# A change to a kernel

A Trainium2 kernel in Tile. Each change is traced through the code before it is run; then its result is given, and at the end why.

## The inputs

The reference program's inputs, by name, type and shape:

~~~text
x: float32 [3125, 256]
src: int32 [103125]
dst: int32 [103125]
edge_attr_2: float32 [103125, 2]
edge_type_16: int32 [103125]
L0_gnn_W_forward: float32 [64, 256]
L0_gnn_W_reverse: float32 [64, 256]
L0_gnn_attn_forward: float32 [1, 4, 64]
L1_gnn_W_self: float32 [256, 256]
L1_gnn_W_neigh: float32 [256, 256]
L2_gnn_Wf: float32 [16, 256, 256]
L2_gnn_Wb: float32 [16, 256, 256]
L2_gnn_loop_weight: float32 [256, 256]
L2_gnn_forward_bias: float32 [256]
L2_gnn_backward_bias: float32 [256]
L2_gnn_self_bias: float32 [256]
L3_gnn_W_P_w: float32 [256, 128]
L3_gnn_W_P_b: float32 [128]
L3_gnn_W_pos: float32 [1, 128]
L3_gnn_q1: float32 [128, 128]
L3_gnn_k1: float32 [128, 128]
L3_gnn_v1: float32 [128, 128]
L3_gnn_ln1_s: float32 [128]
L3_gnn_ln1_b: float32 [128]
L3_gnn_q2: float32 [128, 128]
L3_gnn_k2: float32 [128, 128]
L3_gnn_v2: float32 [128, 128]
L3_gnn_ln2_s: float32 [128]
L3_gnn_ln2_b: float32 [128]
L3_gnn_inv_w: float32 [128, 256]
L3_gnn_inv_b: float32 [256]
~~~

## The kernel

This version passes the check below. Parts that the changes do not touch are left out, as marked.

~~~python
from contextlib import ExitStack
import concourse.bass as bass
import concourse.tile as tile
from concourse import mybir
from concourse._compat import with_exitstack
from concourse.masks import make_identity
F32 = mybir.dt.float32
F32R = mybir.dt.float32r
F16 = mybir.dt.float16
I32 = mybir.dt.int32
AF = mybir.ActivationFunctionType
OP = mybir.AluOpType
AX = mybir.AxisListType
PSUM = bass.MemoryType.PSUM
DRAM = bass.MemoryType.DRAM
N = 3125
E = 103125
NB = 25
BN = 125
CAPC = 34
CAP = CAPC * 128
HI = 39
# ... lines 23 to 25 left out
class Gnn:
    def __init__(self, ctx, tc, a):
# ... lines 28 to 30 left out
        self.dram = ctx.enter_context(tc.tile_pool(name="dram", bufs=1, space=DRAM))
    def consts(self):
# ... lines 33 to 51 left out
        self.TS = self.keep.tile([128, NB, HI], F16, name="TS")
        self.TD = self.keep.tile([128, NB, HI], F16, name="TD")
# ... lines 54 to 56 left out
    def starts(self):
        nc, tc = self.nc, self.tc
        with tc.tile_pool(name="st", bufs=1) as p, tc.tile_pool(name="stp", bufs=1, space=PSUM) as pp:
# ... lines 60 to 63 left out
            nc.sync.dma_start(d[0:124, 825:826],
                              bass.AP(tensor=dst.tensor, offset=dst.offset + 825, ap=[[825, 124], [1, 1]]))
# ... lines 66 to 80 left out
            st = p.tile([1, 25], F32, name="st")
            nc.vector.tensor_scalar(st, tot[:, 0:25], float(E - CAP), None, op0=OP.min)
            self.st_i = self.keep.tile([1, 25], I32, name="st_i")
            nc.vector.tensor_copy(self.st_i, st)
# ... lines 85 to 90 left out
            nc.vector.tensor_scalar(self.flags[:, 0:1], bad, 0.0, None, op0=OP.is_equal)
    def table0(self):
        nc, tc, a = self.nc, self.tc, self.a
        self.T0 = self.dram.tile([N, 136], F32, name="T0")
        with tc.tile_pool(name="t0", bufs=1) as p, tc.tile_pool(name="t0w", bufs=3) as q, \
                tc.tile_pool(name="t0p", bufs=2, space=PSUM) as pp:
# ... lines 97 to 105 left out
            at = p.tile([4, 64], F32, name="at")
            nc.scalar.dma_start(at, a["L0_gnn_attn_forward"].rearrange("o h f -> (o h) f"))
            pt = pp.tile([64, 4], F32, name="pt")
            nc.tensor.transpose(pt, at, self.ident[0:4, 0:4])
# ... lines 110 to 112 left out
                pw = pp.tile([128, 136], F32, name="pw")
# ... lines 114 to 124 left out
                po = pp.tile([BN, 136], F32, name="po")
# ... lines 126 to 133 left out
    def layer0(self):
# ... lines 135 to 138 left out
        with ctx:
# ... lines 140 to 142 left out
            pr = ctx.enter_context(tc.tile_pool(name="l0r", bufs=2))
# ... lines 144 to 146 left out
            pq = ctx.enter_context(tc.tile_pool(name="l0q", bufs=1, space=PSUM))
# ... lines 148 to 153 left out
            for b in range(NB):
# ... lines 155 to 159 left out
                nc.sync.dma_start(si, a["src"][bass.ds(r, CAP)].rearrange("(p c) -> p c", c=CAPC))
                nc.sync.dma_start(di, a["dst"][bass.ds(r, CAP)].rearrange("(p c) -> p c", c=CAPC))
                nc.sync.dma_start(ti, a["edge_type_16"][bass.ds(r, CAP)].rearrange("(p c) -> p c", c=CAPC))
                nc.sync.dma_start(da, a["edge_attr_2"][bass.ds(r, CAP)].rearrange("(p c) t -> p c t", c=CAPC))
                G = pg.tile([128, CAPC, 136], F32, name="G")
                for c in range(CAPC):
                    nc.gpsimd.indirect_dma_start(out=G[:, c, :], out_offset=None, in_=self.T0[:, :],
                                                 in_offset=bass.IndirectOffsetOnAxis(ap=si[:, c:c + 1], axis=0))
# ... lines 168 to 173 left out
                self.bucket(b, si, ti, dl, v, pw, pb, pq, CNT)
# ... lines 175 to 188 left out
                pt = pq.tile([4, 128], F32, name="pt")
# ... lines 190 to 194 left out
                pc = pq.tile([128, 4], F32, name="pc")
# ... lines 196 to 202 left out
                for c0, n in sub:
                    R = pr.tile([128, 9, 261], F32, name="R")
                    OH = pr.tile([128, 9, BN], F32, name="OH")
                    m = pr.tile([128, 9, 64], F32, name="m")
                    t = pr.tile([128, 9, 64], F32, name="t")
# ... lines 208 to 217 left out
                    nc.vector.tensor_tensor(OH[:, 0:n], bc(self.iota[:, 0:BN].unsqueeze(1), [128, n, BN]),
                                            bc(dl[:, c0:c0 + n].unsqueeze(2), [128, n, BN]), op=OP.is_equal)
# ... lines 220 to 224 left out
    def bucket(self, b, si, ti, dl, v, pw, pb, pq, CNT):
# ... lines 226 to 245 left out
        nc.vector.tensor_tensor(OH, bc(self.iotah[:, 0:NB].unsqueeze(2), [128, NB, C]),
                                bc(qm[:, :].unsqueeze(1), [128, NB, C]), op=OP.is_equal)
# ... lines 248 to 250 left out
        pc = pq.tile([128, 2, NB], F32, name="pcn")
# ... lines 252 to 267 left out
        nc.vector.tensor_scalar(thr, q, float(b), 128.0, op0=OP.is_equal, op1=OP.mult)
# ... lines 269 to 297 left out
        nc.vector.tensor_tensor(OL, bc(self.iotah[:, 0:128].unsqueeze(1), [128, C, 128]),
                                bc(loh[:, :].unsqueeze(2), [128, C, 128]), op=OP.is_equal)
        OHH = pb.tile([128, C, 3, HI], F16, name="OHH")
        nc.vector.tensor_tensor(OHH[:, :, 2], bc(self.iotah[:, 0:HI].unsqueeze(1), [128, C, HI]),
                                bc(hih[:, :].unsqueeze(2), [128, C, HI]), op=OP.is_equal)
        for j, pv in enumerate((p1, p2)):
            nc.vector.tensor_tensor(OHH[:, :, j], OHH[:, :, 2], bc(pv[:, :].unsqueeze(2), [128, C, HI]), op=OP.mult)
        ps = pq.tile([128, 2, HI], F32, name="psb")
# ... lines 306 to 309 left out
    def layernorm(self, x, b0, n, eps, p, newton=False):
        nc = self.nc
        st = p.tile([128, n, 6], F32, name="ln_st")
        mv = p.tile([128, n, 2], F32, name="ln_mv")
        for i in range(n):
            nc.vector.bn_stats(st[0:BN, i], x[0:BN, b0 + i])
            nc.vector.bn_aggr(mv[0:BN, i], st[0:BN, i])
        rs = p.tile([128, n], F32, name="ln_rs")
        if newton:
# ... lines 319 to 325 left out
            for _ in range(3):
# ... lines 327 to 355 left out
    def tiles_fit(self, CNT, po):
# ... lines 357 to 367 left out
        nc.vector.tensor_scalar(self.flags[:, 1:2], bad, 0.0, None, op0=OP.is_equal)
def decode(self):
    nc, tc = self.nc, self.tc
    self.TL = self.keep.tile([128, NB, HI], F16, name="TL")
    self.TT = self.keep2.tile([128, NB, HI], F16, name="TT")
    with tc.tile_pool(name="dec", bufs=1) as p:
        d = p.tile([128, NB, HI], F32, name="d")
        ti = p.tile([128, NB, HI], I32, name="ti")
        tf = p.tile([128, NB, HI], F32, name="tf")
# ... lines 377 to 380 left out
        f = p.tile([128, NB, HI], F32, name="f")
# ... lines 382 to 387 left out
def layer1(self):
    nc, tc, a = self.nc, self.tc, self.a
    ctx = ExitStack()
    with ctx:
        po = ctx.enter_context(tc.tile_pool(name="l1o", bufs=1))
        pw = ctx.enter_context(tc.tile_pool(name="l1w", bufs=3))
# ... lines 394 to 397 left out
        with tc.tile_pool(name="l1p", bufs=2, space=PSUM) as pp:
            for b in range(NB):
# ... lines 400 to 415 left out
                for _ in range(4):
# ... lines 417 to 419 left out
                nc.vector.scalar_tensor_tensor(h, wk, -3e38, h, op0=OP.is_equal, op1=OP.mult)
# ... lines 421 to 425 left out
        with tc.tile_pool(name="l1q", bufs=3, space=PSUM) as pp, \
                tc.tile_pool(name="l1r", bufs=2, space=PSUM) as pr:
            for b in range(NB):
                OD = pw.tile([128, HI, BN], F16, name="OD")
                nc.vector.tensor_tensor(OD, bc(self.iotah[:, 1:1 + BN].unsqueeze(1), [128, HI, BN]),
                                        bc(self.TL[:, b].unsqueeze(2), [128, HI, BN]), op=OP.is_equal)
                OS = pw.tile([128, 26, BN], F16, name="OS")
                nc.vector.tensor_tensor(OS, bc(self.iotah[:, 1:1 + BN].unsqueeze(1), [128, 26, BN]),
                                        bc(self.TS[:, b, 0:26].unsqueeze(2), [128, 26, BN]), op=OP.is_equal)
                OP_ = pw.tile([128, 13, 250], F16, name="OP_")
                nc.vector.tensor_tensor(OP_, bc(self.iotah[:, 1:251].unsqueeze(1), [128, 13, 250]),
                                        bc(self.TS[:, b, 26:39].unsqueeze(2), [128, 13, 250]), op=OP.is_equal)
# ... lines 438 to 449 left out
                ps = pr.tile([BN, D], F32, name="ps")
# ... lines 451 to 459 left out
class L12:
    def __init__(self, g):
        self.g, self.nc, self.tc, self.a = g, g.nc, g.tc, g.a
    def phase1(self, W, emit):
        g, nc, tc = self.g, self.nc, self.tc
        with tc.tile_pool(name="l1p", bufs=2, space=PSUM) as pp, tc.tile_pool(name="l1w1", bufs=2) as pw:
            for b in range(NB):
# ... lines 467 to 481 left out
                for _ in range(4):
# ... lines 483 to 485 left out
                nc.vector.scalar_tensor_tensor(h, wk, -3e38, h, op0=OP.is_equal, op1=OP.mult)
# ... lines 487 to 498 left out
    def run(self):
        g, nc, tc, a = self.g, self.nc, self.tc, self.a
        ctx = ExitStack()
        with ctx:
            acc_pool = ctx.enter_context(tc.tile_pool(name="l2acc", bufs=1))
            self.ACC = acc_pool.tile([128, NB, 257], F32, name="ACC2")
            self.Yf = g.dram.tile([16 * N, 512], F16, name="Yf")
            c1 = ExitStack()
            with c1:
# ... lines 508 to 511 left out
                with tc.tile_pool(name="l1wt", bufs=2) as pt:
# ... lines 513 to 520 left out
                    self.WF = g.dram.tile([8, 128, 2 * 2 * 2 * D], F16, name="WF")
# ... lines 522 to 527 left out
    def consts2(self, po):
# ... lines 529 to 538 left out
        for i, n in enumerate(("L2_gnn_forward_bias", "L2_gnn_backward_bias", "L2_gnn_self_bias")):
            ap = a[n]
            nc.sync.dma_start(B3[:, i], bass.AP(tensor=ap.tensor, offset=ap.offset, ap=[[0, 128], [1, D]]))
        self.B3 = B3
        self.IDX = g.keep2.tile([128, NB, HI], I32, name="IDX")
        t = po.tile([128, NB, HI], F32, name="idxt")
        nc.vector.scalar_tensor_tensor(t, g.TT, float(BN), g.TL, op0=OP.mult, op1=OP.add)
        nc.vector.tensor_scalar(self.IDX, t, -1.0, 0.0, op0=OP.add, op1=OP.max)
    def l1_l2b(self, po, pw, H, Wb):
        g, nc, tc, a = self.g, self.nc, self.tc, self.a
        ctx = ExitStack()
        with ctx:
            with tc.tile_pool(name="c2", bufs=1) as pc:
# ... lines 552 to 557 left out
            pq = ctx.enter_context(tc.tile_pool(name="pq", bufs=1, space=PSUM))
# ... lines 559 to 563 left out
            def onehot(b):
                B = Blk()
# ... lines 566 to 568 left out
                def od(h0, n):
                    t = poh.tile([128, 13, 128], F16, name="OD", bufs=4)
                    nc.vector.tensor_tensor(t[:, 0:n], bc(iot, [128, n, 128]),
                                            bc(g.TL[:, b, h0:h0 + n].unsqueeze(2), [128, n, 128]), op=OP.is_equal)
                    for i in range(n):
                        B.OD[h0 + i] = t[:, i]
                def os(h0):
                    t = poh.tile([128, 13, 128], F16, name="OS", bufs=4)
                    nc.vector.tensor_tensor(t, bc(iot, [128, 13, 128]),
                                            bc(g.TS[:, b, h0:h0 + 13].unsqueeze(2), [128, 13, 128]), op=OP.is_equal)
                    for i in range(13):
                        B.OS[h0 + i] = t[:, i]
                def oq(h0, n):
                    t = poh.tile([128, 7, 256], F16, name="OQ", bufs=4)
                    nc.vector.tensor_tensor(t[:, 0:n], bc(g.iotah[:, 1:257].unsqueeze(1), [128, n, 256]),
                                            bc(g.TS[:, b, 26 + h0:26 + h0 + n].unsqueeze(2), [128, n, 256]),
                                            op=OP.is_equal)
# ... lines 586 to 601 left out
            def prepare(b, hold):
                B = onehot(b)
                hold.append(B)
                yield
                ps = pq.tile([128, D], F32, name="ps1")
                for k0 in range(0, NB, 4):
                    n = min(4, NB - k0)
                    pa = pp.tile([128, 4, 128], F32, name="pa")
                    for i in range(n):
                        pr = parts(B, k0 + i)
                        for q, (o, hi) in enumerate(pr):
                            nc.tensor.matmul(pa[:, i], o, B.OD[hi], start=q == 0, stop=q == len(pr) - 1)
# ... lines 614 to 625 left out
                px = pq.tile([128, 2, 128], F32, name="px2")
# ... lines 627 to 634 left out
                B.Yb = g.dram.tile([16 * BN, 512], F16, name=f"Yb{b}")
# ... lines 636 to 646 left out
                pl = pq.tile([128, D], F32, name="ps1")
# ... lines 648 to 653 left out
            for _ in prepare(0, hold):
                pass
            for b in range(NB):
                B = hold.pop(0)
                nxt = prepare(b + 1, hold) if b + 1 < NB else iter(())
                for j in range(13):
                    ks = [k for k in (j, j + 13) if k < NB]
                    his = ks + ([25] if b in ks else []) + [26 + j]
# ... lines 662 to 664 left out
                    for i, hi in enumerate(his):
                        nc.gpsimd.indirect_dma_start(
                            out=t2[:, i, 0:512], out_offset=None, in_=B.Yb[:, :],
                            in_offset=bass.IndirectOffsetOnAxis(ap=self.IDX[:, b, hi:hi + 1], axis=0))
                        G[hi] = t2[:, i]
                    for _ in range(2):
                        next(nxt, None)
                    for k in ks:
                        pk = pp.tile([128, 257], F32, name="pk")
                        pr = parts(B, k)
                        for q, (o, hi) in enumerate(pr):
                            nc.tensor.matmul(pk, o, G[hi][:, 256:513], start=q == 0, stop=False)
                            nc.tensor.matmul(pk[:, 0:256], o, G[hi][:, 0:256], start=False, stop=q == len(pr) - 1)
                        nc.vector.tensor_tensor(self.ACC[0:BN, k], pk[0:BN], self.ACC[0:BN, k], op=OP.add)
                for _ in nxt:
# ... lines 680 to 693 left out
    def fold(self):
        g, nc, tc = self.g, self.nc, self.tc
        with tc.tile_pool(name="fold", bufs=1) as pw:
# ... lines 697 to 709 left out
    def forward(self, b, pl, pgf, pacc, pw, pull):
# ... lines 711 to 716 left out
        for t, n in ((si, "src"), (di, "dst"), (ti, "edge_type_16")):
            nc.sync.dma_start(t, a[n][bass.ds(r, CAP)].rearrange("(p c) -> p c", c=CAPC))
# ... lines 719 to 721 left out
        nc.vector.tensor_scalar(dl, di, float(-BN * b), None, op0=OP.add)
        dh = pl.tile([128, CAPC], F16, name="dh")
        nc.vector.tensor_scalar(dh, dl, -1.0, 300.0, op0=OP.max, op1=OP.min)
        acc = pacc.tile([128, D], F32, name="accf")
        for h0 in range(0, CAPC, 5):
            n = min(5, CAPC - h0)
            G = pgf.tile([128, 5, 512], F16, name="Gf")
            OH = pgf.tile([128, 5, 128], F16, name="OHf")
            nc.vector.tensor_tensor(OH[:, 0:n], bc(g.iotah[:, 0:128].unsqueeze(1), [128, n, 128]),
                                    bc(dh[:, h0:h0 + n].unsqueeze(2), [128, n, 128]), op=OP.is_equal)
            for i in range(n):
                nc.gpsimd.indirect_dma_start(
                    out=G[:, i], out_offset=None, in_=self.Yf[:, :],
                    in_offset=bass.IndirectOffsetOnAxis(ap=ix[:, h0 + i:h0 + i + 1], axis=0))
            pull()
            for i in range(n):
                for s in range(2):
                    nc.tensor.matmul(acc, OH[:, i], G[:, i, 256 * s:256 * s + 256],
                                     start=h0 + i == 0 and s == 0, stop=h0 + i == CAPC - 1 and s == 1)
        nc.vector.scalar_tensor_tensor(xb, acc[0:BN], self.invi[0:BN, b:b + 1], xb, op0=OP.mult, op1=OP.add)
        g.layernorm(g.X, b, 1, 1e-5, pw, newton=True)
class L3:
    def __init__(self, g):
        self.g, self.nc, self.tc, self.a = g, g.nc, g.tc, g.a
    def rows(self):
        g, nc, tc = self.g, self.nc, self.tc
        self.TR = g.dram.tile([2, NB, HI * 128], F16, name="TR")
        with tc.tile_pool(name="tr", bufs=2) as p, tc.tile_pool(name="trp", bufs=2, space=PSUM) as pp:
            idh = p.tile([128, 128], F16, name="idh", bufs=1)
            nc.vector.tensor_copy(idh, g.ident)
            for i, T in enumerate((g.TL, g.TS)):
                for b0 in range(0, NB, 5):
                    s = p.tile([HI, 5, 128], F16, name="trs")
                    for b in range(b0, b0 + 5):
                        t = pp.tile([HI, 128], F16, name="trt")
                        nc.tensor.transpose(t, T[:, b], idh)
                        nc.scalar.activation(s[:, b - b0], t, AF.Copy)
                    nc.sync.dma_start(self.TR[i, b0:b0 + 5].rearrange("b (h l) -> h b l", h=HI), s)
    def setup(self, po):
        g, nc, a = self.g, self.nc, self.a
        self.EMB = po.tile([128, NB, 128], F32, name="EMB")
        nc.vector.memset(self.EMB[96:128], 0.0)
        self.ACC3 = po.tile([128, NB, 136], F32, name="ACC3")
        self.WP = po.tile([128, 2, 128], F32, name="WP")
        nc.sync.dma_start(self.WP, a["L3_gnn_W_P_w"].rearrange("(k p) o -> p k o", p=128))
        self.WQ = po.tile([128, 2, 384], F32, name="WQ")
        for l in range(2):
            for i, n in enumerate("kvq"):
                nc.sync.dma_start(self.WQ[:, l, 128 * i:128 * i + 128], a[f"L3_gnn_{n}{l + 1}"])
        self.WI = po.tile([128, D], F32, name="WI")
        nc.sync.dma_start(self.WI, a["L3_gnn_inv_w"])
        self.BP = po.tile([128, 5, 128], F32, name="BP")
        self.BI = po.tile([128, D], F32, name="BI")
        def row(dst, ap, n):
            nc.scalar.dma_start(dst, bass.AP(tensor=ap.tensor, offset=ap.offset, ap=[[0, 128], [1, n]]))
        for i, n in enumerate(("ln1_s", "ln1_b", "ln2_s", "ln2_b", "W_P_b")):
            row(self.BP[:, i], a["L3_gnn_" + n], 128)
        wp = po.tile([128, 128], F32, name="wpos")
        row(wp, a["L3_gnn_W_pos"], 128)
        nc.vector.tensor_tensor(self.BP[:, 4], self.BP[:, 4], wp, op=OP.add)
        row(self.BI, a["L3_gnn_inv_b"], D)
    def setup_fast(self, po, pk):
        g, nc = self.g, self.nc
        self.KVQ, self.KV, self.Q, self.count = [], [], [], 0
# ... lines 786 to 791 stand in the diff
        self.heads = po.tile([128, 8], F32, name="heads")
        nc.vector.tensor_reduce(self.heads, g.ident[:, :].rearrange("p (h d) -> p h d", h=8), AX.X, OP.add)
        self.zero = po.tile([1, 272], F16, name="zero")
        nc.vector.memset(self.zero, 0.0)
    def tables(self, po):
        l = len(self.Q)
        T = po.tile([128, NB, 2, 384], F16, name=f"KVQ{l}")
        self.KVQ.append(T)
        self.KV.append(T)
        self.Q.append(T[:, :, :, 256:384])
    def embed(self, b, pw, pp):
        g, nc = self.g, self.nc
        px = pp.tile([128, 2, 128], F32, name="po")
        for k in range(2):
            nc.tensor.transpose(px[:, k], g.X[:, b, 128 * k:128 * k + 128], g.ident)
        xf = pw.tile([128, 2, 128], F32, name="xf3")
        nc.scalar.activation(xf, px, AF.Copy)
        pe = pp.tile([128, 384], F32, name="po")
        for k in range(2):
            nc.tensor.matmul(pe[:, 0:128], xf[:, k], self.WP[:, k], start=k == 0, stop=k == 1)
        nc.vector.tensor_tensor(self.EMB[0:BN, b], pe[0:BN, 0:128], self.BP[0:BN, 4], op=OP.add)
    def qkv_psum(self, l, b, pw, pp):
        g, nc = self.g, self.nc
        px = pp.tile([128, 384], F32, name="po")
        nc.tensor.transpose(px[:, 0:128], self.EMB[:, b], g.ident)
        ef = pw.tile([128, 128], F32, name="ef")
        nc.scalar.activation(ef, px[:, 0:128], AF.Copy)
        pe = pp.tile([128, 384], F32, name="po")
        nc.tensor.matmul(pe, ef, self.WQ[:, l], start=True, stop=True)
        return pe
    def qkv(self, l, b, pw, pp):
        nc = self.nc
        pe = self.qkv_psum(l, b, pw, pp)
        T = self.KVQ[l]
        nc.scalar.activation(T[:, b, 0], pe, AF.Copy)
        nc.vector.tensor_tensor(T[:, b, 1], pe, T[:, b, 0], op=OP.subtract)
    def spans(self, chunks):
        at = [db * HI + hi for db, hi, _ in chunks]
        out, i = [], 0
        while i < len(at):
            n = 1
            if i + 1 < len(at) and at[i + 1] > at[i]:
                st = at[i + 1] - at[i]
                while i + n < len(at) and at[i + n] - at[i + n - 1] == st:
                    n += 1
            else:
                st = 1
            out.append((i, n, at[i], st))
            i += n
        return out
    def stage0(self, l, J, pools):
        g, nc = self.g, self.nc
# ... lines 844 to 862 stand in the diff
                iu = [i for i in range(n) if u < len(chunks[i][2])]
# ... lines 864 to 870 stand in the diff
                            i1 += 1
                        nc.scalar.activation(OS[:, i0:i1, 128 * u:128 * u + 128], po[:, i0:i1], AF.Copy)
        else:
            for i0, m, at, st in self.spans(chunks):
                w = 256 if any(two[i0:i0 + m]) else 128
                ts = g.TS[:, :, :].rearrange("p b h -> p (b h)")[:, at:at + (m - 1) * st + 1:st]
                nc.vector.tensor_tensor(OS[:, i0:i0 + m, 0:w], bc(g.iotah[:, 1:1 + w].unsqueeze(1), [128, m, w]),
                                        bc(ts.unsqueeze(2), [128, m, w]), op=OP.is_equal)
        pq = pp.tile([128, 4, 128], F32, name="pq")
        pk = pp.tile([128, 4, 128], F32, name="pk")
        if J.red == "pe":
            i = 0
            while i < n:
                sbs, m = chunks[i][2], 1
                while i + m < n and chunks[i + m][2] == sbs:
# ... lines 886 to 907 stand in the diff
        J.pr = pw.tile([128, 4, 128], F32, name="pr", bufs=self.nb["pr"])
        if J.red == "pool":
            ks = pw.tile([128, 4, 128], F32, name="ks", bufs=self.nb["ks"])
            nc.scalar.activation(ks[:, 0:n], pk[:, 0:n], AF.Copy)
            nc.gpsimd.tensor_tensor(J.pr[:, 0:n], ks[:, 0:n], qs[:, 0:n], op=OP.mult)
        else:
            nc.vector.tensor_tensor(J.pr[:, 0:n], pk[:, 0:n], qs[:, 0:n], op=OP.mult)
    def stage1(self, l, J, pools):
        nc = self.nc
        pw, pp = pools
        n = J.n
        at = J.at = pw.tile([128, 4, 8], F32, name="at")
        if J.red == "pe":
            sc = pp.tile([128, 4, 8], F32, name="ps")
            for i in range(n):
                nc.tensor.matmul(sc[:, i], J.pr[:, i], self.heads, start=True, stop=True)
        else:
            sc = pw.tile([128, 4, 8], F32, name="sc")
            nc.vector.tensor_reduce(sc[:, 0:n], J.pr[:, 0:n].rearrange("p c (h d) -> p c h d", h=8), AX.X, OP.add)
        nc.vector.tensor_scalar(at[:, 0:n], sc[:, 0:n], 10.0, -10.0, op0=OP.min, op1=OP.max)
    def stage1b(self, l, J, pools):
        nc = self.nc
        pw, pp = pools
        n = J.n
# ... lines 932 to 938 stand in the diff
        nc.vector.tensor_tensor(R[:, 0:n, 0:128].rearrange("p c (h d) -> p c h d", h=8),
                                pv[:, 0:n].rearrange("p c (h d) -> p c h d", h=8),
                                bc(R[:, 0:n, 128:136].unsqueeze(3), [128, n, 8, 16]), op=OP.mult)
        if J.agg != "f32":
            S = J.S = pw.tile([128, 4, 2, 136], F32R, name="S3", bufs=self.nb["S3"])
            nc.scalar.activation(S[:, 0:n, 0], R[:, 0:n], AF.Copy)
            (nc.gpsimd if J.agg == "pool" else nc.vector).tensor_tensor(S[:, 0:n, 1], R[:, 0:n], S[:, 0:n, 0],
                                                                        op=OP.subtract)
    def stage2(self, J, accs):
        nc = self.nc
        for i, (db, hi, sbs) in enumerate(J.chunks):
            for u, sb in enumerate(sbs):
                ap, last = accs(i, sb)
                if J.agg == "f32":
                    nc.tensor.matmul(ap[:, 0:136], J.OS[:, i, 128 * u:128 * u + 128], J.R[:, i], start=False, stop=last)
                else:
                    nc.tensor.matmul(ap, J.OS[:, i, 128 * u:128 * u + 128],
                                     J.S[:, i].rearrange("p t w -> p (t w)"), start=False, stop=last)
    def jobs(self, l, groups, pools, pa, flush, style):
        class Job:
            pass
        flat = [(c, gi) for gi, (ch, _) in enumerate(groups) for c in ch]
        left = [{k: sum(k in c[2] for c in ch) for k in ks} for ch, ks in groups]
        pcs = {}
        def last(J):
            def accs(i, sb):
                gi = J.part[i][1]
                if (gi, sb) not in pcs:
                    pcs[gi, sb] = pa.tile([128, 272], F32, name=f"pc{groups[gi][1].index(sb)}")
                    self.nc.tensor.matmul(pcs[gi, sb], self.zero[:, 0:128], self.zero, start=True, stop=False)
                left[gi][sb] -= 1
                return pcs[gi, sb], left[gi][sb] == 0
            self.stage2(J, accs)
            for gi in sorted({gi for _, gi in J.part}):
                if not any(left[gi].values()):
                    flush(groups[gi], [pcs.pop((gi, k)) for k in groups[gi][1]], pa)
        js = []
        for i0 in range(0, len(flat), 4):
            J = Job()
            J.part = flat[i0:i0 + 4]
            J.chunks = [c for c, _ in J.part]
            js.append(J)
        m = len(js)
        for i in range(m + 3):
            if i >= 3:
                last(js[i - 3])
            if 2 <= i <= m + 1:
                self.stage1b(l, js[i - 2], pools)
            if 1 <= i <= m:
                self.stage1(l, js[i - 1], pools)
            if i < m:
                js[i].os, js[i].red, js[i].agg = style(self.count, js[i])
                self.count += 1
                self.stage0(l, js[i], pools)
            yield 1
    def step_groups(self, j):
        pair = [[k for k in (i, i + 13) if k < NB] for i in range(13)]
        new, out = pair[j], []
        for i in range(j + 1):
            ks = pair[i]
            dbs = new if i < j else [k for p in pair[:j + 1] for k in p]
            dbs = sorted(dbs)
            ch = [(db, k, [k]) for k in ks for db in dbs]
            if i == j:
                ch += [(k, 25, [k]) for k in ks]
            out.append((ch + [(db, 26 + i, ks) for db in dbs], ks))
        return out
    def finish(self, l, k0, n, pw, eng=None):
# ... lines 1007 to 1016 left out
        eng.tensor_tensor(e, S[:, :, 0:128], e, op=OP.add)
        yield 1
        yield from self.ln(e, n, 1e-6, pw)
        eng.tensor_tensor(e, e, bc(self.BP[0:BN, 2 * l:2 * l + 1], [BN, n, 128]), op=OP.mult)
        eng.tensor_tensor(e, e, bc(self.BP[0:BN, 2 * l + 1:2 * l + 2], [BN, n, 128]), op=OP.add)
        yield 1
    def ln(self, x, n, eps, p):
        nc = self.nc
        st = p.tile([BN, n, 6], F32, name="ln_st")
        mv = p.tile([BN, n, 2], F32, name="ln_mv")
        for i in range(n):
            nc.vector.bn_stats(st[:, i], x[:, i])
        for i in range(n):
            nc.vector.bn_aggr(mv[:, i], st[:, i])
        y = p.tile([BN, n], F32, name="ln_rs")
        v = p.tile([BN, n], F32, name="ln_v")
        t = p.tile([BN, n], F32, name="ln_t")
        nc.vector.tensor_scalar(v, mv[:, :, 1], eps, None, op0=OP.add)
        nc.vector.tensor_scalar(y[:, :].bitcast(I32), v[:, :].bitcast(I32), 1, None, op0=OP.logical_shift_right)
        nc.vector.tensor_scalar(y[:, :].bitcast(I32), y[:, :].bitcast(I32), -1.0, float(0x5F3759DF), op0=OP.mult,
                                op1=OP.add)
        yield 1
        for _ in range(3):
            nc.vector.tensor_tensor(t, y, y, op=OP.mult)
            nc.vector.scalar_tensor_tensor(t, t, -0.5, v, op0=OP.mult, op1=OP.mult)
            nc.vector.scalar_tensor_tensor(y, t, 1.5, y, op0=OP.add, op1=OP.mult)
            yield 1
        nc.vector.scalar_tensor_tensor(t, mv[:, :, 0], -1.0, y, op0=OP.mult, op1=OP.mult)
        for i in range(n):
            nc.scalar.activation(x[:, i], x[:, i], AF.Identity, scale=y[:, i:i + 1], bias=t[:, i:i + 1])
        yield 1
    def output(self, k0, n, out, pw, pp):
        g, nc = self.g, self.nc
        x = g.X[0:BN, k0:k0 + 13 * n - 12:13]
        for i in range(n):
            b = k0 + 13 * i
            px = pp.tile([128, 384], F32, name="po")
            nc.tensor.transpose(px[:, 0:128], self.EMB[:, b], g.ident)
            ef = pw.tile([128, 128], F32, name="ef")
            nc.scalar.activation(ef, px[:, 0:128], AF.Copy)
            pe = pp.tile([128, 384], F32, name="po")
            nc.tensor.matmul(pe[:, 0:256], ef, self.WI, start=True, stop=True)
            nc.vector.tensor_tensor(x[:, i], pe[0:BN, 0:256], x[:, i], op=OP.add)
            yield 1
        yield from self.ln(x, n, 1e-5, pw)
        for i in range(n):
            b = k0 + 13 * i
            nc.sync.dma_start(out[b * BN:b * BN + BN], g.X[0:BN, b])
    def run(self, l12, out):
        nc, tc, g = self.nc, self.tc, self.g
        ctx = ExitStack()
        with ctx:
            po = ctx.enter_context(tc.tile_pool(name="l3o", bufs=1))
            pn = ctx.enter_context(tc.tile_pool(name="l3n", bufs=2))
            c1 = ctx.enter_context(ExitStack())
            pk = c1.enter_context(tc.tile_pool(name="l3k", bufs=1, side="right"))
            pw = c1.enter_context(tc.tile_pool(name="l3w", bufs=3, side="right"))
            self.nb = dict(bt=2, qs=2, pr=2, ks=2, OT=3, OS3=3, R3=2, S3=2)
            self.setup(po)
            self.setup_fast(po, pk)
            nc.vector.memset(self.ACC3, 0.0)
            bg, ends, width = [], [], [4]
            def style1(i, J):
                if ends:
# ... lines 1081 to 1087 stand in the diff
                    self.two = tc.tile_pool(name=tag + "q", bufs=2, space=PSUM)
                    self.names = two
                def __enter__(self):
                    self.p1, self.p2 = self.one.__enter__(), self.two.__enter__()
                    return self
                def __exit__(self, *e):
                    self.two.__exit__(*e)
                    self.one.__exit__(*e)
                def tile(self, shape, dt, name):
                    return (self.p2 if name in self.names else self.p1).tile(shape, dt, name=name)
            def tick():
                for q in bg[:width[0]]:
                    if next(q, 0) == 0:
                        bg.remove(q)
            def flush1(gr, pc, pp):
                ks = gr[1]
                sl = slice(ks[0], ks[-1] + 1, 13)
                for k, p in zip(ks, pc):
                    for t in range(2):
                        nc.vector.tensor_tensor(self.ACC3[0:BN, k], p[0:BN, 136 * t:136 * t + 136], self.ACC3[0:BN, k],
                                                op=OP.add)
                if gr in groups[12]:
                    bg.append(end1(ks, pp))
            def end1(ks, pp):
                yield from self.finish(0, ks[0], len(ks), pn, nc.gpsimd)
                for i, k in enumerate(ks):
                    self.qkv(1, k, pn, ends[i % 2])
                    yield 1
            order = [k for j in range(13) for k in (j, j + 13) if k < NB]
            groups = [self.step_groups(j) for j in range(13)]
            two = {"pk"}
            with Psum("l31", two) as pp:
                ready, pools = [], (pw, pp)
                def pull(k=2):
                    for _ in range(k):
                        while ready:
                            if next(ready[0], 0) == 0:
                                ready.pop(0)
                            else:
                                break
                        tick()
                with tc.tile_pool(name="l2l", bufs=2) as pl, tc.tile_pool(name="l2g", bufs=4) as pgf, \
                        tc.tile_pool(name="l2p", bufs=1, space=PSUM) as pacc:
                    for b in order:
                        l12.forward(b, pl, pgf, pacc, pn, pull)
                        self.embed(b, pn, pp)
                        self.qkv(0, b, pn, pp)
                        if b >= 12:
                            ready.append(self.jobs(0, groups[b % 13], pools, pp, flush1, style1))
                self.tables(ctx.enter_context(tc.tile_pool(name="l3t", bufs=1)))
                with tc.tile_pool(name="l3e", bufs=1, space=PSUM) as pe2:
                    ends += [pe2, pp]
                    while ready or bg:
# ... lines 1141 to 1147 stand in the diff
                ks = gr[1]
                sl = slice(ks[0], ks[-1] + 1, 13)
                lo = pn.tile([BN, 2, 136], F32, name="lo3")
                for i, (k, p) in enumerate(zip(ks, pc)):
                    nc.scalar.activation(self.ACC3[0:BN, k], p[0:BN, 0:136], AF.Copy)
                    nc.scalar.activation(lo[:, i], p[0:BN, 136:272], AF.Copy)
                nc.gpsimd.tensor_tensor(self.ACC3[0:BN, sl], lo[:, 0:len(ks)], self.ACC3[0:BN, sl], op=OP.add)
                bg.append(end2(ks, pp))
            def end2(ks, pp):
                yield from self.finish(1, ks[0], len(ks), pn, nc.gpsimd)
                yield from self.output(ks[0], len(ks), out, pn, pp)
            groups2 = []
            for ks in [[k for k in (j, j + 13) if k < NB] for j in range(13)]:
                c = [(db, k, [k]) for k in ks for db in range(NB)] + [(k, 25, [k]) for k in ks]
                groups2.append((c + [(db, 26 + ks[0], ks) for db in range(NB)], ks))
            with Psum("l32", {"pk", "pv"}) as pp:
                for _ in self.jobs(1, groups2, (pw, pp), pp, flush2, style2):
                    tick()
                while bg:
                    tick()
SE = 125
SL = E // SE
class Slow:
    def __init__(self, g):
        self.g, self.nc, self.tc, self.a = g, g.nc, g.tc, g.a
    def load(self, p, i, names):
        nc, a = self.nc, self.a
        out = []
        for n in names:
            w = 2 if n == "edge_attr_2" else 1
            t = p.tile([SE, w], F32 if w == 2 else I32, name="ld_" + n)
            ap = a[n][bass.ds(i * SE, SE)]
            nc.sync.dma_start(t, ap if w == 2 else ap.rearrange("(p c) -> p c", c=1))
            out.append(t)
        return out
    def gather(self, out, table, idx):
        self.nc.gpsimd.indirect_dma_start(out=out, out_offset=None, in_=table[:, :],
                                          in_offset=bass.IndirectOffsetOnAxis(ap=idx[:, 0:1], axis=0))
    def spread(self, p, pp, node, rhs, ACC, w):
        g, nc = self.g, self.nc
        d = p.tile([SE, NB], F32, name="sp_d")
        nf = p.tile([SE, 1], F32, name="sp_n")
        nc.vector.tensor_copy(nf, node)
        nc.vector.scalar_tensor_tensor(d, g.iota[0:SE, 0:NB], -float(BN), bc(nf, [SE, NB]), op0=OP.mult, op1=OP.add)
        for b in range(NB):
            oh = p.tile([SE, BN], F32, name="sp_oh")
            nc.vector.tensor_scalar(oh, g.iota[0:SE, 0:BN], d[:, b:b + 1], None, op0=OP.is_equal)
            ps = pp.tile([BN, w], F32, name="sp_ps")
            nc.tensor.matmul(ps, oh, rhs, start=True, stop=True)
            nc.vector.tensor_tensor(ACC[0:BN, b, 0:w], ACC[0:BN, b, 0:w], ps, op=OP.add)
    def scores0(self, p, i):
        g, nc = self.g, self.nc
        si, da = self.load(p, i, ("src", "edge_attr_2"))
        G = p.tile([SE, 2, 68], F32, name="G")
        self.gather(G[:, :, :].rearrange("p t w -> p (t w)"), g.T0, si)
        for t in range(2):
            nc.vector.tensor_scalar(G[:, t], G[:, t], da[:, t:t + 1], None, op0=OP.mult)
        m = p.tile([SE, 68], F32, name="m")
        nc.vector.tensor_tensor(m, G[:, 0], G[:, 1], op=OP.add)
        s = p.tile([SE, 4], F32, name="s")
        nc.vector.scalar_tensor_tensor(s, m[:, 64:68], 0.2, m[:, 64:68], op0=OP.mult, op1=OP.max)
        return m, s
    def layer0(self):
        g, nc, tc = self.g, self.nc, self.tc
        with tc.tile_pool(name="s0", bufs=1) as po, tc.tile_pool(name="s0w", bufs=2) as p, \
                tc.tile_pool(name="s0p", bufs=2, space=PSUM) as pp:
# ... lines 1214 to 1245 left out
    def layer1(self):
        g, nc, tc, a = self.g, self.nc, self.tc, self.a
        HT = g.dram.tile([N, D], F32, name="HT")
        L = L12(g)
        with tc.tile_pool(name="s1o", bufs=1) as po, tc.tile_pool(name="s1w", bufs=2) as p:
# ... lines 1251 to 1255 left out
            with tc.tile_pool(name="s1p", bufs=2, space=PSUM) as pp:
# ... lines 1257 to 1268 left out
    def layer2(self):
        g, nc, tc, a = self.g, self.nc, self.tc, self.a
        YT = [g.dram.tile([16 * N, D], F32, name=f"YT{d}") for d in range(2)]
        with tc.tile_pool(name="s2o", bufs=1) as po, tc.tile_pool(name="s2w", bufs=2) as p:
            with tc.tile_pool(name="s2q", bufs=1) as q, tc.tile_pool(name="s2r", bufs=2, space=PSUM) as pr:
                XT = q.tile([128, 2, NB, BN], F32, name="XT")
                for b in range(NB):
                    px = pr.tile([128, 2, 128], F32, name="px")
# ... lines 1277 to 1280 left out
                for i, n in enumerate(("L2_gnn_forward_bias", "L2_gnn_backward_bias", "L2_gnn_self_bias")):
                    ap = a[n]
                    nc.sync.dma_start(B3[:, i], bass.AP(tensor=ap.tensor, offset=ap.offset, ap=[[0, 128], [1, D]]))
                wl = q.tile([128, 2, D], F32, name="wl")
                nc.sync.dma_start(wl, a["L2_gnn_loop_weight"].rearrange("(k p) o -> p k o", p=128))
                for d, n in enumerate(("L2_gnn_Wf", "L2_gnn_Wb")):
                    for r in range(16):
                        w = p.tile([128, 2, D], F32, name="w")
                        nc.sync.dma_start(w, a[n][r].rearrange("(k p) o -> p k o", p=128))
                        for b in range(NB):
                            ps = pr.tile([BN, D], F32, name="ps")
# ... lines 1292 to 1297 left out
                for b in range(NB):
                    ps = pr.tile([BN, D], F32, name="ps")
# ... lines 1300 to 1307 left out
            with tc.tile_pool(name="s2p", bufs=2, space=PSUM) as pp:
                with tc.For_i(0, SL, 1) as i:
                    si, di, ti = self.load(p, i, ("src", "dst", "edge_type_16"))
                    for d, (at, to) in enumerate(((si, di), (di, si))):
                        ix = p.tile([SE, 1], I32, name="ix")
                        nc.vector.scalar_tensor_tensor(ix, ti, float(N), at, op0=OP.mult, op1=OP.add)
# ... lines 1314 to 1327 left out
    def layer3(self, out):
        g, nc, tc, a = self.g, self.nc, self.tc, self.a
        L = L3(g)
        KVT = g.dram.tile([N, 256], F32, name="KVT")
        QT = g.dram.tile([N, 128], F32, name="QT")
        with tc.tile_pool(name="s3o", bufs=1) as po, tc.tile_pool(name="s3w", bufs=2) as p, \
                tc.tile_pool(name="s3p", bufs=2, space=PSUM) as pp:
# ... lines 1335 to 1337 left out
            for l in range(2):
                for b in range(NB):
                    pe = L.qkv_psum(l, b, p, pp)
                    s = p.tile([BN, 384], F32, name="qs")
# ... lines 1342 to 1345 left out
                with tc.For_i(0, SL, 1) as i:
# ... lines 1347 to 1353 left out
                    at = p.tile([SE, 8], F32, name="ats")
                    nc.vector.tensor_reduce(at, q[:, :].rearrange("p (h d) -> p h d", h=8), AX.X, OP.add)
                    nc.vector.tensor_scalar(at, at, 10.0, -10.0, op0=OP.min, op1=OP.max)
                    nc.scalar.activation(R[:, 128:136], at, AF.Exp)
# ... lines 1358 to 1361 left out
                for b in range(NB):
                    for _ in L.finish(l, b, 1, p):
                        pass
            for b in range(NB):
                xb = g.X[0:BN, b]
                nc.vector.tensor_tensor(xb, xb, L.BI[0:BN], op=OP.add)
                for _ in L.output(b, 1, out, p, pp):
                    pass
@with_exitstack
def kernel_body(ctx, tc, ins, out):
# ... lines 1372 to 1383 left out
    with tc.If(ok > 0) as c:
        l3, l12 = L3(g), L12(g)
        with tc.tile_pool(name="keep2", bufs=1) as g.keep2:
# ... lines 1387 to 1414 left out
~~~

## The check

Each version is built for the chip and then run in the instruction-level simulator with its race detector on. The run must end, and the outputs must be finite and agree with the reference within bounds. A version can fail by a data race, a semaphore race, a deadlock, NaN or inf, wrong values, a read of memory that it has not written, or a refusal by the build. The simulator fills memory that was never written with NaN and refuses most reads of bytes that still belong to an earlier tile. Tile gives a tile its slot at its first write; tiles of one tag take their slots in the order in which the code first writes them, while other ready work may be reordered; a deadlock over slots is found when the kernel is built.

## Change 1, to the kernel above

~~~diff
--- before.py
+++ after.py
@@ -786,6 +786,7 @@
         self.idh = po.tile([128, 128], F16, name="idh")
         nc.vector.tensor_copy(self.idh, g.ident)
         self.tables(pk)
+        self.OTD = g.dram.tile([NB * HI, 128, 384], F16, name="OTD")
         self.pcol = po.tile([128, 2], F32, name="pcol")
         nc.gpsimd.iota(self.pcol, pattern=[[128, 2]], base=1, channel_multiplier=1,
                        allow_small_or_imprecise_dtypes=True)
@@ -844,19 +845,28 @@
         pw, pp = pools
         chunks = J.chunks
         n = J.n = len(chunks)
-        bt = pw.tile([128, 2, 4, 128], F16, name="bt", bufs=self.nb["bt"])
-        TR = self.TR[:, :, :]
+        two = [len(s) > 1 for _, _, s in chunks]
+        OT = J.OT = pw.tile([128, 4, 3, 128], F16, name="OT", bufs=self.nb["OT"])
+        if l == 0:
+            bt = pw.tile([128, 4, 2, 128], F16, name="bt", bufs=self.nb["bt"])
+            TR = self.TR[:, :, :]
+            for i0, m, at, st in self.spans(chunks):
+                for w in range(2):
+                    ap = bass.AP(tensor=TR.tensor, offset=TR.offset + (w * NB * HI + at) * 128,
+                                 ap=[[0, 128], [st * 128, m], [1, 128]])
+                    nc.sync.dma_start(bt[:, i0:i0 + m, w], ap)
+            nc.vector.tensor_scalar(OT[:, 0:n, 0:2], bt[:, 0:n], self.pcol[:, 0:1], None, op0=OP.is_equal)
+            if any(two):
+                i0, i1 = two.index(True), n - two[::-1].index(True)
+                nc.vector.tensor_scalar(OT[:, i0:i1, 2], bt[:, i0:i1, 1], self.pcol[:, 1:2], None, op0=OP.is_equal)
         for i0, m, at, st in self.spans(chunks):
-            for w in range(2):
-                ap = bass.AP(tensor=TR.tensor, offset=TR.offset + (w * NB * HI + at) * 128,
-                             ap=[[0, 128], [st * 128, m], [1, 128]])
-                nc.sync.dma_start(bt[:, w, i0:i0 + m], ap)
-        two = [len(s) > 1 for _, _, s in chunks]
-        OT = J.OT = pw.tile([128, 3, 4, 128], F16, name="OT", bufs=self.nb["OT"])
-        nc.vector.tensor_scalar(OT[:, 0:2, 0:n], bt[:, :, 0:n], self.pcol[:, 0:1], None, op0=OP.is_equal)
-        if any(two):
-            i0, i1 = two.index(True), n - two[::-1].index(True)
-            nc.vector.tensor_scalar(OT[:, 2, i0:i1], bt[:, 1, i0:i1], self.pcol[:, 1:2], None, op0=OP.is_equal)
+            w = 384 if any(two[i0:i0 + m]) else 256
+            o = OT[:, i0:i0 + m].rearrange("p c w e -> p c (w e)")[:, :, 0:w]
+            d = self.OTD[at:at + (m - 1) * st + 1:st, :, 0:w].rearrange("c p w -> p c w")
+            if l == 0:
+                nc.sync.dma_start(d, o)
+            else:
+                nc.sync.dma_start(o, d)
         OS = J.OS = pw.tile([128, 4, 256], F32 if J.agg == "f32" else F32R, name="OS3", bufs=self.nb["OS3"])
         if J.os == "pe":
             for u in range(2):
@@ -864,7 +874,7 @@
                 if iu:
                     po = pp.tile([128, 4, 128], F16, name="po")
                     for i in iu:
-                        nc.tensor.transpose(po[:, i], OT[:, 1 + u, i], self.idh)
+                        nc.tensor.transpose(po[:, i], OT[:, i, 1 + u], self.idh)
                     for i0 in [i for i in iu if i - 1 not in iu]:
                         i1 = i0
                         while i1 in iu:
@@ -886,22 +896,22 @@
                     m += 1
                 for u, sb in enumerate(sbs):
                     for s in range(2):
-                        nc.tensor.matmul(pq[:, i:i + m], self.Q[l][0:BN, sb, s], OT[0:BN, 1 + u, i:i + m],
+                        nc.tensor.matmul(pq[:, i:i + m], self.Q[l][0:BN, sb, s], OT[0:BN, i:i + m, 1 + u],
                                          start=u == 0 and s == 0, stop=u == len(sbs) - 1 and s == 1)
                 i += m
             for i, (db, hi, sbs) in enumerate(chunks):
                 for s in range(2):
-                    nc.tensor.matmul(pk[:, i], self.KV[l][0:BN, db, s, 0:128], OT[0:BN, 0, i],
+                    nc.tensor.matmul(pk[:, i], self.KV[l][0:BN, db, s, 0:128], OT[0:BN, i, 0],
                                      start=s == 0, stop=s == 1)
         else:
             for i, (db, hi, sbs) in enumerate(chunks):
                 for u, sb in enumerate(sbs):
                     for s in range(2):
-                        nc.tensor.matmul(pq[:, i], OT[0:BN, 1 + u, i], self.Q[l][0:BN, sb, s],
+                        nc.tensor.matmul(pq[:, i], OT[0:BN, i, 1 + u], self.Q[l][0:BN, sb, s],
                                          start=u == 0 and s == 0, stop=u == len(sbs) - 1 and s == 1)
             for i, (db, hi, sbs) in enumerate(chunks):
                 for s in range(2):
-                    nc.tensor.matmul(pk[:, i], OT[0:BN, 0, i], self.KV[l][0:BN, db, s, 0:128],
+                    nc.tensor.matmul(pk[:, i], OT[0:BN, i, 0], self.KV[l][0:BN, db, s, 0:128],
                                      start=s == 0, stop=s == 1)
         qs = pw.tile([128, 4, 128], F32, name="qs", bufs=self.nb["qs"])
         nc.scalar.activation(qs[:, 0:n], pq[:, 0:n], AF.Copy)
@@ -932,7 +942,7 @@
         pv = pp.tile([128, 4, 128], F32, name="pv")
         for i, (db, hi, sbs) in enumerate(J.chunks):
             for s in range(2):
-                nc.tensor.matmul(pv[:, i], J.OT[0:BN, 0, i], self.KV[l][0:BN, db, s, 128:256],
+                nc.tensor.matmul(pv[:, i], J.OT[0:BN, i, 0], self.KV[l][0:BN, db, s, 128:256],
                                  start=s == 0, stop=s == 1)
         R = J.R = pw.tile([128, 4, 136], F32, name="R3", bufs=self.nb["R3"])
         nc.scalar.activation(R[:, 0:n, 128:136], J.at[:, 0:n], AF.Exp)
@@ -1081,7 +1091,7 @@
                     return style2(i, J)
                 return "pe", "dve", ("dve" if len(J.chunks[0][2]) > 1 else "f32")
             def style2(i, J):
-                return ("pe" if i % 2 else "dve"), ("pool" if i % 5 else "dve"), "pool"
+                return ("pe" if i % 4 == 0 else "dve"), "pool", ("f32" if i % 4 == 0 else "pool")
             class Psum:
                 def __init__(self, tag, two):
                     self.one = tc.tile_pool(name=tag + "p", bufs=1, space=PSUM)
@@ -1141,7 +1151,7 @@
                         pull()
             c1.close()
             pw = ctx.enter_context(tc.tile_pool(name="l3x", bufs=3))
-            self.nb = dict(bt=3, qs=2, pr=3, ks=2, OT=4, OS3=4, R3=3, S3=3)
+            self.nb = dict(bt=3, qs=2, pr=2, ks=2, OT=3, OS3=3, R3=2, S3=2)
             for b in range(NB):
                 nc.gpsimd.tensor_tensor(g.X[0:BN, b], g.X[0:BN, b], self.BI[0:BN], op=OP.add)
             def flush2(gr, pc, pp):
~~~

### Trace

1. Hunks in order.
 - `setup_fast`: new DRAM tile `OTD`, [975, 128, 384] F16.
 - `stage0` head: `bt` and `OT` become chunk-major ([128,4,2,128] and [128,4,3,128]). For `l == 0`, `OT` is built as before and stored to `OTD`; for layer 1 it is loaded from there. `w` is 384 or 256 per span.
 - `stage0` transposes and matmuls, and `stage1b`: indices change from `OT[.., u, i]` to `OT[.., i, u]`.
 - `style2`: new modes per job.
 - `self.nb` for the second phase: smaller buffer counts.

2. `OTD` allocation. NB*HI = 25*39 = 975 rows of 128*384 F16, 98,304 bytes each, about 96 MB. It lies in the bufs=1 `dram` pool and takes no SBUF. The largest index is 24*39+38 = 974, and the slice end `at + (m-1)*st + 1` is at most 975, so it is in bounds. Within a row the partition step is 384 and the last dim is contiguous.

3. Layer 0 build, shapes. `OT[:, 0:n, 0:2]` is [128,n,2,128], and `bt[:, 0:n]` matches. The load `bt[:, i0:i0+m, w]` is [128,m,128], matching [[0,128],[st*128,m],[1,128]]. The write to index 2 covers `OT[:, i0:i1, 2]`, where `i0` is the first chunk with two source blocks and `i1` one past the last. Other chunks never get their third 128 columns in this tile, which suffices for the matmuls: they index `1 + u` only for `u < len(sbs)`.

4. The store reads `OT[:, i0:i0 + m].rearrange("p c w e -> p c (w e)")[:, :, 0:w]`, with `w = 384 if any(two[i0:i0 + m]) else 256`. Question: can one span contain both kinds of chunk? If so, a one-block chunk's third plane is read though step 3 left it unwritten. `spans` joins chunks of any kind whose `at = db*39+hi` rises by a constant step, so the sequences decide.

5. First trip, `step_groups(0)`: dbs [0,13], chunks (0,0),(13,0),(0,13),(13,13),(0,25),(13,25),(0,26),(13,26). The `at` values are 0,507,13,520 | 25,532,26,533. Spans: {0,507}, {13,520}, {25,532}, {26,533}. The last has two=T,T; the others are all F. No mixture, and the store stays inside written columns.

6. Middle trip, j=1. For i=0 the new dbs are [1,14]: 39,546,52,559,65,572. Job 0 is 39,546,52,559. Job 1 is 65,572 followed by (0,1)=1 and (1,1)=40: spans {65,572} T,T and {1,40} F,F. For i=1 the later jobs are 508,547,14,53; then 521,560,64,571; then 27,66,534,573, all T. For j up to 11 each older group has six chunks with steps +507,-494,+507,-494,+507, and all runs have even length, so jobs cut at even positions. Moving to the 26+i row falls in `at` each time (with i==j, from the hi=25 chunk down to db 0). These trips are clean.

7. Last trip, j=12. `pair[12]` is [12] alone, since 25 is not below NB. For each i<12, `new` = [12] and `ks` = [i, i+13], so the chunks are (12,i,[i]), (12,i+13,[i+13]), (12,26+i,[i,i+13]). Their `at` values are 468+i, 481+i, 494+i: a constant step of 13, rising. Job 0 holds 468,481,494,469 with two = [F,F,T,F]. `spans` gives (0,3,468,13) and (3,1,469,1).

8. With that job: `two.index(True)` = 2 and n - two[::-1].index(True) = 4-1 = 3, so only `OT[:, 2:3, 2]` is written. The first span takes w = 384, and `nc.sync.dma_start(d, o)` reads `OT[:, 0:3]` over all 384 columns. `OT[:, 0, 2]` and `OT[:, 1, 2]` have no writer in this tile. Job 1 is 482,495,470,483 with two F,T,F,F: span {482,495} also takes 384 and reads `OT[:, 0, 2]` unwritten.

9. Whether something else fills those bytes: `OT` is a fresh tile of a three-slot tag, and no memset or other write to it is printed in the `stage0` code shown. The slot's previous content is from an earlier job; for example, job 1 of j=1 wrote plane 2 of its chunks 0 and 1. So the bytes hold either an earlier tile's data or the initial NaN. The copied columns would not reach the result, because a one-block chunk never uses plane 2, but the read itself is what the check refuses.

10. The j=12 jobs are certain to run: `if b >= 12` appends `groups[b % 13]` for b=12, the last of `order`, and `while ready or bg` follows. The condition is index arithmetic and does not depend on data or schedule.

11. Layer 1 reads. Lists are (db,k) for db 0..24 with step 39, then hi=25, then 26+j; each change of kind falls in `at` (for j=11, from (24,24)=960 to 454, then 961 to 37). No span mixes. Every two-block row was stored with 384 in layer 0, and coverage of the (db,hi) pairs is complete: i<j gives new dbs, i==j gives all earlier ones. Both phases access the Tile-tracked `OTD`, so the store to load order is kept.

12. Reindexed matmuls. The moving operand `OT[0:BN, i:i+m, 1+u]` is [125,m,128] with chunk step 384, and the output is at most 512 fp32, one bank. Partition dim 0 is unchanged. The element order (chunk, edge) matches `pq[:, i:i+m]`.

13. `style2`: "f32" uses `ap[:, 0:136]`, with `J.OS` in F32 and `J.R`; columns 136:272 were zeroed by the opening `self.zero` matmul, whose `start=True` opens the bank. Mixing widths across jobs already has defined values. "pool" copies `pk` to SBUF before GpSimd multiplies, so GpSimd does not touch PSUM, as the Trainium skill's PSUM page demands. `nb` only shrinks; `OT` and `OS3` at 3 serve a job alive for four loop steps, with `last(js[i-3])` issued before `stage0` of job i, so the slot is released first.

14. Weighing: the only fault found is the 384-wide store of mixed spans, met in the first job of j=12 in layer 0, on every schedule. Layer 1 and the operand reshapes close. The forecast is that the simulator will refuse a DMA read of `OT` columns this tile never wrote.

Verdict before the run: it reads memory that it has not written, or goes out of bounds (chance of passing: 4 in 100).

### Result

The version read memory that it had not written, or went out of bounds.

~~~text
RuntimeError: Attempt to read data for sbuf tensor OT_51970 (id: 5735) accessed memory that's potentially conflicting with
  - OT_51723 (line 849, id: 5704)
~~~

## Trying a fix

Steps 7 to 9 found this fault. Both names, `OT_51970` and the earlier `OT_51723` (line 849), are tiles of the tag `OT`: the 384-wide store reads third planes that still belong to the earlier tile. Building that plane for all `n` chunks covers every mixed span.

~~~diff
--- before.py
+++ after.py
@@ -858,6 +858,5 @@
             nc.vector.tensor_scalar(OT[:, 0:n, 0:2], bt[:, 0:n], self.pcol[:, 0:1], None, op0=OP.is_equal)
             if any(two):
-                i0, i1 = two.index(True), n - two[::-1].index(True)
-                nc.vector.tensor_scalar(OT[:, i0:i1, 2], bt[:, i0:i1, 1], self.pcol[:, 1:2], None, op0=OP.is_equal)
+                nc.vector.tensor_scalar(OT[:, 0:n, 2], bt[:, 0:n, 1], self.pcol[:, 1:2], None, op0=OP.is_equal)
         for i0, m, at, st in self.spans(chunks):
             w = 384 if any(two[i0:i0 + m]) else 256
~~~

A span takes `w` 384 only when `any(two)` holds for its job, and then all three planes of chunks 0 to `n` are written. `bt` is loaded for the same chunks, and no tile or slot is added. Layer 1 loads 384 columns only for two-block rows, which were stored whole. The remaining risk is a second fault in the `OTD` traffic or in the new `style2` modes, which the run had not reached. Chance of passing: 85 in 100.

The patched version passed the check.

The run confirms the fault's cause and clears the change's other hunks together, none proven alone; the patched version was not run on a chip. With the patch the store reads only bytes that its own tile has written. It gives up the narrower `i0:i1` write: one-block chunks get a third plane that no matmul uses. "which the run had not reached" is too broad: layer 0's stores for earlier trips come first in the code. All jobs of `groups[12]` take their modes from `style2`, since `ends` is filled before they start, but the message does not show how much of that work had run.

## Why change 1 failed

The check's stated rule on bytes of an earlier tile decides the case: a store may read only columns that its own tile has written.

By the code, the stale columns 256:384 of one-block rows are never loaded in layer 1, whose spans do not mix, so only the checker objects (chip not run). The patch therefore only quiets the check: it fills columns that nothing uses, and the outputs do not depend on them. In the passing kernel, mixed spans only drove `bt` loads and `OS` writes.

The trace in hindsight. The forecast was right, and steps 7 and 8 decided it. The result settles step 9's doubt: the bytes were an earlier `OT`'s. The pass of the patched version agrees with steps 11 and 12.

Step 6 is false in "all runs have even length": at j=2 the `i == j` group has dbs 0,1,2,13,14,15, so runs of 3. Its conclusion holds because `at` falls wherever the block count changes.

Step 13 is false in "`OT` and `OS3` at 3 serve a job alive for four loop steps" as regards `OT`: its last reader is `stage1b`, two steps after `stage0`, so three steps. Four holds for `OS`.

To carry over. When per-chunk operations are merged into one DMA over a span, check that every chunk in the span has all the columns written that the widest one needs, including the last trip, where group sizes change.
